# A change to a kernel

A Trainium2 kernel in raw Bass. Each change is traced through the code before it is run; then its result is given, and at the end why.

## The inputs

The reference program's inputs, by name, type and shape:

~~~text
x: float32 [16, 64, 256]
ctx_2048: float32 [16, 64, 256]
mask_BxS2_bk0: bool [16, 64]
L0_attn_Wq: float32 [256, 256]
L0_attn_Wk: float32 [256, 256]
L0_attn_Wv: float32 [256, 256]
L0_attn_Wo: float32 [256, 256]
L0_ffn_w_router: float32 [8, 256]
L0_ffn_wg: float32 [8, 640, 256]
L0_ffn_wu: float32 [8, 640, 256]
L0_ffn_wd: float32 [8, 256, 640]
L0_ffn_sg: float32 [2, 640, 256]
L0_ffn_su: float32 [2, 640, 256]
L0_ffn_sd: float32 [2, 256, 640]
L1_attn_Wq: float32 [256, 256]
L1_attn_Wk: float32 [256, 64]
L1_attn_Wv: float32 [256, 64]
L1_attn_Wo: float32 [256, 256]
L1_attn_lam: float32 [16]
L1_ffn_router_w: float32 [16, 256]
L1_ffn_expert_bias: float32 [16]
L1_ffn_gate_proj: float32 [16, 256, 224]
L1_ffn_up_proj: float32 [16, 256, 224]
L1_ffn_down_proj: float32 [16, 224, 256]
~~~

## The kernel

This version passes the check below. Parts that the changes do not touch are left out, as marked.

~~~python
from contextlib import ExitStack
import numpy as np
import concourse.bass as bass
from concourse import mybir
F32 = mybir.dt.float32
F32R = mybir.dt.float32r
BF16 = mybir.dt.bfloat16
U8 = mybir.dt.uint8
ALU = mybir.AluOpType
ACT = mybir.ActivationFunctionType
AX = mybir.AxisListType.X
P = 128
BATCH, SEQ, D = 16, 64, 256
TOKENS = BATCH * SEQ
TILES = TOKENS // P
C = D // P
B2 = P // SEQ
HEADS, HD = 16, 16
PAIRS = HEADS // 2
CH = HEADS // C
KV = 4
JP = 2
# ... lines 23 to 26 left out
SB, G4 = 4, 4
E0, SHARED0, I0, TOP0 = 8, 2, 640, 2
E1, I1, TOP1 = 16, 224, 4
# ... lines 30 to 32 left out
K_ID, K_COS, K_SIN0, K_SIN1, K_H16, K_B8, K_CAUSAL, K_TRI0, K_TRI1, K_ONE4, K_COS1 = (
    0, 128, 144, 160, 176, 184, 192, 256, 320, 576, 580)
K_ALL = 596
A_QK, A_V, A_O, A_R = 0, 512, 768, 1024
A_ALL = 1032
W_QK, W_V, W_O, W_R = 0, 320, 384, 640
W_ALL = 656
# ... lines 40 to 44 left out
        self.eng, self.sem, self.per_round = eng, sem, per_round
    def start(self, i, n=0):
        self.base, self.n = i * self.per_round, n
    def done(self, ins):
        ins.then_inc(self.sem, 1)
        self.n += 1
    def wait(self):
        self.eng.wait_ge(self.sem, self.base + self.n)
    def end(self):
        assert self.n == self.per_round, (self.n, self.per_round)
def bc(ap, axis, n):
    ap = ap.unsqueeze(axis)
    shape = list(ap.shape)
    shape[axis] = n
    return ap.broadcast_to(shape)
# ... lines 60 to 65 left out
        K = whole.enter_context(nc.sbuf_tensor("K", [P, K_ALL], F32))
        ps = whole.enter_context(nc.psum_tensor("ps", [P, 8, 512], F32))
# ... lines 68 to 98 left out
def attention0(nc, x, consts, w_attn, ctx_rows, ctx_cols, mask, X, xh, xl, K, ps, comb_dram):
    ctx = ExitStack()
    semaphores = []
    with ctx:
        def sb(name, shape, dt=F32):
            return ctx.enter_context(nc.sbuf_tensor("a_" + name, shape, dt))
        def slots(name, shape, dt=F32):
            return [sb(f"{name}{s}", shape, dt) for s in range(2)]
        def sem(name):
            semaphores.append(nc.alloc_semaphore("a_" + name))
            return semaphores[-1]
        W = sb("W", [P, C, A_ALL])
# ... lines 111 to 117 left out
        logits = sb("logits", [P, TILES, E0])
# ... lines 119 to 130 left out
        xt = slots("xt", [P, D])
        xn = slots("xn", [P, D])
        xT = slots("xT", [P, C, P])
        rot = slots("rot", [P, 512])
        qk = slots("qk", [P, 512])
# ... lines 136 to 141 left out
        PT = slots("PT", [P, PAIRS, P])
        aT = slots("aT", [P, C, P])
# ... lines 144 to 149 left out
        loaded = sem("loaded")
        ctx_loaded = [sem(f"ctx_loaded{s}") for s in range(2)]
        set_up = sem("set_up")
        bufs_set = sem("bufs_set")
# ... lines 154 to 169 left out
        kT_turned = sem("kT_turned")
# ... lines 171 to 173 left out
        shifted = sem("shifted")
# ... lines 175 to 178 left out
        pT_ready = [sem(f"pT_ready{h}") for h in range(2)]
        pv_ready = sem("pv_ready")
        aT_ready = sem("aT_ready")
# ... lines 182 to 191 left out
        logits_kept = sem("logits_kept")
# ... lines 193 to 198 left out
        ident = K[:, K_ID:K_ID + P]
# ... lines 200 to 257 left out
            def apply_norm(i, s, k):
                t = i * 2 + s
                dve.wait_ge(rstd_ready, i * 6 + 2 * k + s + 1)
                nc.vector.tensor_scalar(xn[s][:], xt[s][:], mv[s][:, 0:1], rstd[s][:], ALU.subtract, ALU.mult).then_inc(xn_ready, 1)
# ... lines 262 to 291 left out
            def keep_pT(i, s):
                dve.wait_ge(pT_turned[1], i * 2 + s + 1)
                nc.vector.tensor_copy(PT[s][:, 4:8, :], ps[:, 4 * s + 3, :].rearrange("p (h q) -> p h q", h=4)).then_inc(pT_ready[1], 1)
            def add_attention(i, s):
                t = i * 2 + s
                dve.wait_ge(attn_ready, i * 2 + s + 1)
                step.done(nc.vector.tensor_tensor(xt[s][:], ps[:, 4 * s + 2, 0:D], X[:, t, :], ALU.add))
                step.wait()
# ... lines 300 to 319 left out
            def low_part(i, s):
                t = i * 2 + s
                dve.wait_ge(xh_ready, i * 2 + s + 1)
                nc.vector.tensor_tensor(xl[:, :, bass.ds(t * P, P)], xT[s][:], xh[:, :, bass.ds(t * P, P)].bitcast(F32),
                                        ALU.subtract).then_inc(low_ready, 1)
# ... lines 325 to 377 left out
            def keep_xT(i, s, k):
                act.wait_ge(xn_turned, i * 6 + 2 * k + s + 1)
                nc.scalar.copy(xT[s][:], ps[:, 4 * s, 0:D].rearrange("p (c t) -> p c t", c=C)).then_inc(xT_ready, 1)
# ... lines 381 to 387 left out
            def keep_qT(i, s):
                act.wait_ge(qT_turned, i * 2 + s + 1)
                nc.scalar.copy(qT[s][:], ps[:, 4 * s, 0:D].rearrange("p (c t) -> p c t", c=C)).then_inc(qT_ready, 1)
            def exps(i, s):
                act.wait_ge(shifted, i * 2 + s + 1)
                nc.scalar.activation(e[s][:], e[s][:], ACT.Exp, scale=float(HD) ** -0.5).then_inc(exp_ready, 1)
            def keep_pT(i, s):
                act.wait_ge(pT_turned[0], i * 2 + s + 1)
                nc.scalar.copy(PT[s][:, 0:4, :], ps[:, 4 * s, :].rearrange("p (h q) -> p h q", h=4)).then_inc(pT_ready[0], 1)
            def keep_aT(i, s):
                act.wait_ge(pv_ready, i * 2 + s + 1)
                nc.scalar.copy(aT[s][:], ps[:, 4 * s + 1, 0:D].rearrange("p (c t) -> p c t", c=C)).then_inc(aT_ready, 1)
# ... lines 400 to 405 left out
            def high_part(i, s):
                t = i * 2 + s
                act.wait_ge(xT_ready, i * 6 + 4 + s + 1)
                nc.scalar.copy(xh[:, :, bass.ds(t * P, P)], xT[s][:]).then_inc(xh_ready, 1)
            def keep_logits(i, s):
                t = i * 2 + s
                act.wait_ge(logits_ready, i * 2 + s + 1)
                nc.scalar.copy(logits[:, t, :], ps[:, 4 * s + 1, 0:E0]).then_inc(logits_kept, 1)
# ... lines 414 to 442 left out
            def turn_xn(i, s, k):
                pe.wait_ge(xn_ready, i * 6 + 2 * k + s + 1)
                for c in range(C):
                    mm = nc.tensor.transpose(ps[:, 4 * s, c * P:(c + 1) * P], xn[s][:, c * P:(c + 1) * P], ident)
                mm.then_inc(xn_turned, 1)
# ... lines 448 to 557 left out
def experts(nc, tag, w_dram, comb_dram, chunks, per_body, hidden, w_slots, h_slots, X, xh, xl, K, ps, out):
# ... lines 559 to 568 left out
        row, end, of = j * P, (j + 1) * P, []
# ... lines 570 to 577 left out
    with ctx:
        def sb(name, shape, dt=F32):
            return ctx.enter_context(nc.sbuf_tensor(f"{tag}_{name}", shape, dt))
        def sem(name):
            semaphores.append(nc.alloc_semaphore(f"{tag}_{name}"))
            return semaphores[-1]
# ... lines 584 to 614 left out
        ident = K[:, K_ID:K_ID + P]
# ... lines 616 to 738 left out
        def _(pe):
# ... lines 740 to 791 left out
            for t in range(TILES):
                if t >= 4:
                    pe.wait_ge(x_added, t - 3)
                for c in range(C):
                    part = oT[c][t // 4][:, (t % 4) * P:(t % 4 + 1) * P]
# ... lines 797 to 799 left out
def attention1(nc, w_attn, ctx_rows, ctx_lhs, lam, bias, X, xh, xl, K, ps, ctx_dram, comb_dram):
    ctx = ExitStack()
    semaphores = []
    UNITS = B2 * JP
# ... lines 804 to 806 left out
    QROWS, KROWS = 96, 96 + G4
    RING = 4
# ... lines 809 to 815 stand in the diff
    VS = 64 + 8
    assert sorted(M_TURN + G_TURN) == list(range(TURNS))
    with ctx:
        def sb(name, shape, dt=F32):
            return ctx.enter_context(nc.sbuf_tensor("b_" + name, shape, dt))
        def slots(name, shape, dt=F32):
            return [sb(f"{name}{s}", shape, dt) for s in range(2)]
        def sem(name):
            semaphores.append(nc.alloc_semaphore("b_" + name))
            return semaphores[-1]
        W = sb("W", [P, C, W_ALL])
# ... lines 827 to 832 left out
        logits = sb("logits", [P, TILES, E1])
# ... lines 834 to 844 left out
        xt = [sb(f"xt{n}", [P, D]) for n in range(3)]
        xn = [sb(f"xn{n}", [P, D]) for n in range(3)]
        xT = [sb(f"xT{n}", [P, C, P]) for n in range(3)]
        rot = slots("rot", [P, 320])
        qk = slots("qk", [P, 320])
# ... lines 850 to 857 left out
        PT = slots("PT", [P, UNITS, 2, P])
        aT = slots("aT", [P, C, P])
        craw = sb("craw", [P, TILES, D])
        cmp = craw[:].rearrange("p t d -> p (t d)")[:, 0:TILES * E1 * E1]
        chigh = sb("chigh", [P, TILES, D], F32R)
        clow = sb("clow", [P, TILES, D], F32R)
        Q = slots("Q", [KROWS, SB, D], F32R)
        Cx = slots("Cx", [KROWS, SB, G4, D], F32R)
# ... lines 866 to 869 left out
        ret = slots("ret", [P, 2, D])
        rden = sb("rden", [P, D])
        selr = sb("selr", [P, 2, 64])
# ... lines 873 to 878 stand in the diff
        pool_step = sem("pool_step")
# ... lines 880 to 889 left out
        kT_turned = sem("kT_turned")
# ... lines 891 to 893 left out
        shifted = sem("shifted")
# ... lines 895 to 901 left out
        pT_ready = [sem(f"pT_ready{h}") for h in range(2)]
        pv_ready = sem("pv_ready")
        aT_ready = sem("aT_ready")
        attn_ready = sem("attn_ready")
        ctx_loaded = [sem(f"ctx_loaded{s}") for s in range(2)]
        ctx_high = sem("ctx_high")
        ctx_low = sem("ctx_low")
# ... lines 909 to 921 left out
        ret_ready = sem("ret_ready")
# ... lines 923 to 926 left out
        logits_kept = sem("logits_kept")
# ... lines 928 to 935 left out
        block = ctx.enter_context(nc.Block())
# ... lines 937 to 942 stand in the diff
            return at(t - 1), at(t), at(t + 1), at(t + 2)
# ... lines 944 to 948 left out
        def _(sp):
            sp.dma_start(W[:], w_attn).then_inc(loaded, 16)
# ... lines 951 to 955 left out
            def place_ctx(t, s):
                for n, part in enumerate((0, 1, 0)):
                    for g in range(G4):
                        rows = slice(32 * n + 8 * g, 32 * n + 8 * g + 8)
                        src = ctx_dram[part, t].rearrange("(b g r) n -> g r b n", b=SB, g=G4)[g]
# ... lines 961 to 982 left out
        def _(pool):
            step = Steps(pool, pool_step, POOL_STEPS)
            nc.gpsimd.memset(half[:], -0.5)
            for s in range(2):
                nc.gpsimd.memset(Vbd[s][:], 0.0)
# ... lines 988 to 995 stand in the diff
                n = 2 if k == 2 else s
                pool.wait_ge(var_ready[k], t + 1)
                nc.gpsimd.tensor_tensor(rstd[n][:], veps[n][:], half[:, 0:1], ALU.pow).then_inc(rstd_ready[k], 1)
            def differences(tile, b):
                t, s, _ = tile
                u = slice(b * JP, (b + 1) * JP)
                pool.wait_ge(w_ready, t * B2 + b + 1)
# ... lines 1003 to 1006 left out
                nc.gpsimd.tensor_tensor(d[s][:, u].rearrange("p u g k -> p (u g) k"), e4[:, :, 0], e4[:, :, 1],
                                        ALU.subtract).then_inc(diff_ready, 1)
            def normalise_diff(tile, b):
                t, s, _ = tile
                u = slice(b * JP, (b + 1) * JP)
                pool.wait_ge(relu_ready, t * B2 + b + 1)
# ... lines 1013 to 1043 stand in the diff
            for t in range(2 * LOOP_END - 1, TILES + 1):
                advance(*around(t))
        @block.vector
        def _(dve):
# ... lines 1048 to 1067 stand in the diff
                nc.vector.tensor_copy(seen[n][:], stats[n][:])
                steps.done(nc.vector.bn_aggr(mv[n][:], stats[n][:]))
                steps.wait()
                nc.vector.tensor_scalar(veps[n][:], mv[n][:, 1:2], EPS, None, ALU.add).then_inc(var_ready[k], 1)
            def apply_norm(t, n, k):
                dve.wait_ge(rstd_ready[k], t + 1)
                nc.vector.tensor_scalar(xn[n][:], xt[n][:], mv[n][:, 0:1], rstd[n][:], ALU.subtract, ALU.mult).then_inc(xn_ready[k], 1)
            def take(tile):
                t, s, _ = tile
                a1_steps.start(t)
                a1_steps.done(nc.vector.tensor_copy(xt[s][:], X[:, t, :]))
                a1_steps.wait()
# ... lines 1080 to 1087 stand in the diff
                sin = bc(K[:, K_SIN1:K_SIN1 + HD], 1, HEADS + KV).rearrange("p h (e d) -> p h e d", e=2)
                r4 = rot[s][:].rearrange("p (h e d) -> p h e d", e=2, d=HD // 2)
                a1_steps.done(nc.vector.tensor_tensor(r4, q4[:, :, ::-1, :], sin, ALU.mult))
                a1_steps.wait()
                nc.vector.tensor_tensor(qk[s][:], qk[s][:], rot[s][:], ALU.add).then_inc(rope_ready, 1)
# ... lines 1093 to 1107 stand in the diff
                eu = e[s][:, u].rearrange("p g h k -> p (g h) k")
                nc.vector.tensor_tensor(eu, sc, bc(m, 2, SEQ), ALU.subtract).then_inc(shifted, 1)
                if u == UNITS - 1:
                    a1_steps.end()
            def weights(tile, b):
# ... lines 1113 to 1123 left out
            def diff_sums(tile, b):
                t, s, _ = tile
                dve.wait_ge(relu_ready, t * B2 + b + 1)
                ds = dsum[s][:, b * JP * KV:(b + 1) * JP * KV]
                a2_steps.done(nc.vector.tensor_reduce(ds, d[s][:, b * JP:(b + 1) * JP].rearrange("p u g k -> p (u g) k"), AX, ALU.add))
                a2_steps.wait()
                a2_steps.done(nc.vector.tensor_scalar(ds, ds, 1e-6, None, ALU.add))
                a2_steps.wait()
                nc.vector.reciprocal(ds, ds).then_inc(dsum_ready, 1)
# ... lines 1133 to 1143 stand in the diff
                a2_steps.end()
            def low_q(tile):
# ... lines 1146 to 1148 left out
                rows = Q[s][64:96].rearrange("p b m -> p (b m)")
                nc.vector.tensor_tensor(rows, spread, rows.bitcast(F32), ALU.subtract).then_inc(q_low, 1)
            def maxima(tile, n):
                t, s, _ = tile
                b, c, h = n // (2 * C), n // 2 % C, n % 2
                dve.wait_ge(s_ready, t * SU + n + 1)
                nc.vector.tensor_reduce(smax[s][:, b, c, 2 * h:2 * h + 2], ps[:, FIRST + n % 2, :].rearrange("p (g n) -> p g n", g=2),
                                        AX, ALU.max, negate=True).then_inc(s_max, 1)
            def add_cross(tile):
# ... lines 1158 to 1166 stand in the diff
                normalise(c_steps, t, 2, 2)
                c_steps.done(nc.vector.tensor_copy(X[:, t, :], xt[2][:]))
                c_steps.end()
            def low_part(tile):
                t, s, _ = tile
# ... lines 1172 to 1262 stand in the diff
            for t in range(2 * LOOP_END - 1, TILES + 1):
                advance(*around(t))
            dve.wait_ge(logits_kept, TILES)
# ... lines 1266 to 1284 left out
            for n in range(2):
                nc.vector.tensor_copy(combT[:, n * 512:(n + 1) * 512], ps[0:E1, n, :]).then_inc(combT_ready, 1)
        @block.scalar
        def _(act):
            def keep_xT(t, n, k, bank):
                act.wait_ge(xn_turned[k], t + 1)
                nc.scalar.copy(xT[n][:], ps[:, bank, 0:D].rearrange("p (c t) -> p c t", c=C)).then_inc(xT_ready[k], 1)
            def place_v(tile):
                t, s, _ = tile
# ... lines 1294 to 1307 stand in the diff
                t, s, _ = tile
                act.wait_ge(shifted, t * UNITS + (b + 1) * JP)
                eb = e[s][:, b * JP:(b + 1) * JP].rearrange("p u g h k -> p (u g h k)")
                nc.scalar.activation(eb, eb, ACT.Exp, scale=SC).then_inc(exp_ready, 1)
            def relu(tile, b):
                t, s, _ = tile
                act.wait_ge(diff_ready, t * B2 + b + 1)
                db = d[s][:, b * JP:(b + 1) * JP].rearrange("p u g k -> p (u g k)")
                nc.scalar.activation(db, db, ACT.Relu).then_inc(relu_ready, 1)
# ... lines 1317 to 1327 stand in the diff
                if not isinstance(t, int) or t >= 2:
                    act.wait_ge(pvx_done, (t - 1) * GT)
                nc.scalar.copy(VT[s][:, :, :, 0:8], vraw[s][:].rearrange("p c (b j d) -> p (c b) j d", j=G4, d=8)).then_inc(vt_ready, 1)
            def high_q(tile):
                t, s, _ = tile
                act.wait_ge(q_spread, t + 1)
                nc.scalar.copy(Q[s][0:QROWS].rearrange("p b m -> p (b m)"),
                               ps[0:QROWS, FIRST:FIRST + 2, :].rearrange("p u n -> p (u n)")).then_inc(q_high, 1)
            def keep_max(tile, b):
                t, s, _ = tile
                act.wait_ge(turn_filled, t * TURNS + M_TURN[b] + 1)
                nc.scalar.copy(Q[s][QROWS:KROWS, b], ps[QROWS:KROWS, RETS + M_TURN[b] % 2, 0:D]).then_inc(turn_read, 1)
# ... lines 1340 to 1346 left out
            def keep_ret(tile):
                t, s, _ = tile
                act.wait_ge(pvx_done, (t + 1) * GT)
                nc.scalar.copy(ret[s][:], ps[:, OUT, :].rearrange("p (k m) -> p k m", k=2)).then_inc(ret_ready, 1)
            def high_part(tile):
                t, s, _ = tile
                act.wait_ge(xT_ready[2], t + 1)
                nc.scalar.copy(xh[:, :, bass.ds(t * P, P)], xT[2][:]).then_inc(xh_ready, 1)
# ... lines 1355 to 1418 stand in the diff
            for t in range(2 * LOOP_END - 1, TILES + 1):
                advance(*around(t))
            act.wait_ge(l_shifted, 1)
            nc.scalar.activation(scores[:], logits[:], ACT.Exp).then_inc(l_exp, 1)
        @block.tensor
        def _(pe):
            def turn_xn(t, n, k, bank):
                pe.wait_ge(xn_ready[k], t + 1)
                for c in range(C):
                    mm = nc.tensor.transpose(ps[:, bank, c * P:(c + 1) * P], xn[n][:, c * P:(c + 1) * P], ident)
                mm.then_inc(xn_turned[k], 1)
            def project(tile):
# ... lines 1431 to 1437 stand in the diff
                    for h in range(2):
# ... lines 1439 to 1454 stand in the diff
                    pe.wait_ge(qT_ready, t + 1)
                    pe.wait_ge(k_placed, t + 1)
                elif u == 1:
                    pe.wait_ge(v_placed, t + 1)
# ... lines 1459 to 1465 stand in the diff
                                 Kbd[s][:, b].rearrange("p h k -> p (h k)"), start=False, stop=True).then_inc(scored, 1)
            def turn_probs(tile, b):
                t, s, _ = tile
# ... lines 1469 to 1475 stand in the diff
                for b in range(B2):
# ... lines 1477 to 1483 stand in the diff
            def project_out(tile):
# ... lines 1485 to 1491 stand in the diff
                t, s, _ = tile
                pe.wait_ge(xn_ready[1], t + 1)
                for b in range(SB):
                    dst = ps[0:QROWS, FIRST + b // 2, b % 2 * D:(b % 2 + 1) * D]
                    mm = nc.tensor.matmul(dst, sel[:, b].rearrange("p n r -> p (n r)"), xn[s][:], start=True, stop=True)
                mm.then_inc(q_spread, 1)
            def first_scores(tile, n):
# ... lines 1499 to 1504 left out
                elif n >= 2:
                    pe.wait_ge(s_max, t * SU + n - 1)
                nc.tensor.matmul(ps[:, FIRST + n % 2, :], Q[s][0:QROWS, b, c * P:(c + 1) * P],
                                 Cx[s][0:QROWS, b, 2 * h:2 * h + 2, :].rearrange("p g n -> p (g n)"),
                                 start=True, stop=True).then_inc(s_ready, 1)
# ... lines 1510 to 1516 stand in the diff
                                          start=True, stop=True, tile_position=(0, QROWS))
                mm.then_inc(turn_filled, 1)
            def second_scores(tile, g):
                t, s, _ = tile
                pe.wait_ge(turn_read, t * TURNS + (M_TURN[g // G4] + 1 if g == 0 else G_TURN[g] - 1))
# ... lines 1522 to 1525 left out
            def weigh_ctx(tile, g):
# ... lines 1527 to 1532 left out
                for c in range(C):
                    v = VT[s][:, c * SB + block_of].rearrange("p j x -> p (j x)")[:, j * 64:(j + 1) * 64]
# ... lines 1535 to 1579 stand in the diff
                        if j == G4 - 1 and g < GT - 1:
                            turn_max(now, block_of + 1)
                        second_scores(now, g)
                        if j < 2 and block_of + 1 < SB:
# ... lines 1584 to 1634 stand in the diff
            for t in range(2 * LOOP_END - 1, TILES + 1):
# ... lines 1636 to 1655 left out
    for at, n in ((K_TRI0, E0), (K_TRI1, E1)):
# ... lines 1657 to 1659 left out
def kernel(x, ctx_2048, mask_BxS2_bk0, L0_attn_Wq, L0_attn_Wk, L0_attn_Wv, L0_attn_Wo, L0_ffn_w_router, L0_ffn_wg,
# ... lines 1661 to 1665 left out
    def rows(w):
# ... lines 1667 to 1704 left out
~~~

## The check

Each version is built for the chip and then run in the instruction-level simulator with its race detector on. The run must end, and the outputs must be finite and agree with the reference within bounds. A version can fail by a data race, a semaphore race, a deadlock, NaN or inf, wrong values, a read of memory that it has not written, or a refusal by the build. The simulator fills memory that was never written with NaN and refuses most reads of bytes that still belong to an earlier tile.

## Change 1, to the kernel above

~~~diff
--- before.py
+++ after.py
@@ -809,7 +809,6 @@
     A1_STEPS, A2_STEPS, C_STEPS, POOL_STEPS = 8, 11, 6, 2
     SU = SB * C * 2
     FIRST, RETS, OUT = 3, 5, 7
-    CB = 2
     M_TURN = [0] + [5 * b - 1 for b in range(1, SB)]
     G_TURN = [g + 1 + (g + 1) // G4 - (g == GT - 1) for g in range(GT)]
     TURNS = GT + SB
@@ -873,6 +872,7 @@
         loaded = sem("loaded")
         set_up = sem("set_up")
         bufs_set = sem("bufs_set")
+        c1_cleared = sem("c1_cleared")
         a1_step = sem("a1_step")
         a2_step = sem("a2_step")
         c_step = sem("c_step")
@@ -937,6 +937,7 @@
         ident = K[:, K_ID:K_ID + P]
         PAIR_LOOP = TILES // 2
         LOOP_END = PAIR_LOOP - 1
+        TURNED, QK, V, QTURNED, KTURNED, UNIT, PROBS, WEIGHED, PROJECTED = 1, 2, 1, 0, 2, (2, 1, 0, 2), (1, 0), 2, 0
         def at(t):
             return (t, t % 2, t // 2) if 0 <= t < TILES else None
         def around(t):
@@ -988,8 +989,7 @@
                 nc.gpsimd.memset(VT[s][:], 0.0).then_inc(vt_cleared, 1)
                 pool.wait_ge(vt_cleared, s + 1)
                 nc.gpsimd.memset(VT[s][:, :, :, 32:40], 1.0)
-                last = nc.gpsimd.memset(Cx[s][:].bitcast(F32), 0.0)
-            last.then_inc(bufs_set, 1)
+            nc.gpsimd.memset(Cx[0][:].bitcast(F32), 0.0).then_inc(bufs_set, 1)
             pool.wait_ge(bufs_set, 1)
             def rsqrt(tile, k):
                 t, s, _ = tile
@@ -1013,31 +1013,23 @@
                 pool.wait_ge(dsum_ready, t * B2 + b + 1)
                 db = d[s][:, u].rearrange("p u g k -> p (u g) k")
                 nc.gpsimd.tensor_tensor(db, db, bc(dsum[s][:, b * JP * KV:(b + 1) * JP * KV], 2, SEQ), ALU.mult).then_inc(probs_ready, 1)
-            def second_half(a, c):
-                step.start(a[0])
-                differences(a, 0)
-                if c is not None:
-                    rsqrt(c, 2)
-                differences(a, 1)
-                for b in range(B2):
-                    normalise_diff(a, b)
-                step.end()
-            def start_up():
-                rsqrt(at(0), 0)
-                second_half(at(0), None)
-                rsqrt(at(1), 0)
-                rsqrt(at(0), 1)
-            def advance(done, now, next1, next2):
-                if next1 is not None:
-                    second_half(next1, done)
-                elif done is not None:
+            def advance(done, now, attn, head):
+                if done is not None:
                     rsqrt(done, 2)
-                if next2 is not None:
-                    rsqrt(next2, 0)
-                if next1 is not None:
-                    rsqrt(next1, 1)
-            start_up()
-            advance(*around(0))
+                if attn is not None:
+                    step.start(attn[0])
+                    for b in range(B2):
+                        differences(attn, b)
+                if head is not None:
+                    rsqrt(head, 0)
+                if attn is not None:
+                    for b in range(B2):
+                        normalise_diff(attn, b)
+                    step.end()
+                    rsqrt(attn, 1)
+            rsqrt(at(0), 0)
+            for t in (-1, 0):
+                advance(*around(t))
             with pool.Fori(1, LOOP_END) as i:
                 advance(*odd_step(i))
                 advance(*even_step(i))
@@ -1048,20 +1040,12 @@
             a1_steps = Steps(dve, a1_step, A1_STEPS)
             a2_steps = Steps(dve, a2_step, A2_STEPS)
             c_steps = Steps(dve, c_step, C_STEPS)
-            dve.wait_ge(loaded, 64)
-            dve.wait_ge(bufs_set, 1)
+            nc.vector.memset(Cx[1][:].bitcast(F32), 0.0).then_inc(c1_cleared, 1)
             nc.vector.tensor_copy(idb[:], ident).then_inc(set_up, 1)
             nc.vector.tensor_copy(causal[:], K[:, K_CAUSAL:K_CAUSAL + SEQ]).then_inc(set_up, 1)
             nc.vector.tensor_copy(sel[:], bc(ident.rearrange("p (b r) -> p b r", b=SB), 2, 3)).then_inc(set_up, 1)
             nc.vector.tensor_copy(selr[:].rearrange("p q (h r) -> p q h r", h=2),
                                   ident.rearrange("p (h q r) -> p q h r", h=2, q=2)).then_inc(set_up, 1)
-            for s in range(2):
-                for b in range(SB):
-                    one = K[QROWS:KROWS, K_ONE4:K_ONE4 + G4]
-                    ins = nc.vector.tensor_copy(Cx[s][QROWS:KROWS, b], bc(one, 2, D))
-                ins.then_inc(bufs_set, 1)
-            dve.wait_ge(ctx_high, 1)
-            nc.vector.tensor_tensor(clow[:], craw[:], chigh[:].bitcast(F32), ALU.subtract).then_inc(ctx_low, 1)
             def normalise(steps, t, n, k):
                 steps.done(nc.vector.bn_stats(stats[n][:], xt[n][:]))
                 steps.wait()
@@ -1080,8 +1064,9 @@
                 normalise(a1_steps, t, s, 0)
             def rope(tile):
                 t, s, _ = tile
+                a1_steps.start(t, 3)
                 dve.wait_ge(qk_ready, t + 1)
-                src = ps[:, 1, 0:320]
+                src = ps[:, QK, 0:320]
                 nc.vector.tensor_tensor(qk[s][:].rearrange("p (h d) -> p h d", d=HD), src.rearrange("p (h d) -> p h d", d=HD),
                                         bc(K[:, K_COS1:K_COS1 + HD], 1, HEADS + KV), ALU.mult)
                 q4 = src.rearrange("p (h e d) -> p h e d", e=2, d=HD // 2)
@@ -1093,15 +1078,15 @@
             def place_k(tile):
                 t, s, _ = tile
                 dve.wait_ge(kT_turned, t + 1)
-                kT = ps[0:SEQ, 1, 0:P].rearrange("p (b k) -> p b k", b=B2)
+                kT = ps[0:SEQ, KTURNED, 0:P].rearrange("p (b k) -> p b k", b=B2)
                 nc.vector.tensor_tensor(Kbd[s][:], bc(kT, 2, BLK), bc(bc(K[0:SEQ, K_B8:K_B8 + BLK], 1, B2), 3, SEQ),
                                         ALU.mult).then_inc(k_placed, 1)
             def shift(tile, u):
                 t, s, _ = tile
-                if u == 2:
-                    a1_steps.start(t, A1_STEPS - 2)
+                if u == 0:
+                    a1_steps.start(t, A1_STEPS - UNITS)
                 dve.wait_ge(scored, t * UNITS + u + 1)
-                sc = ps[:, u % 3, :].rearrange("p (h k) -> p h k", k=SEQ)
+                sc = ps[:, UNIT[u], :].rearrange("p (h k) -> p h k", k=SEQ)
                 m = mx[s][:, u * BLK:(u + 1) * BLK]
                 a1_steps.done(nc.vector.tensor_reduce(m, sc, AX, ALU.max))
                 a1_steps.wait()
@@ -1133,11 +1118,11 @@
             def keep_pT(tile):
                 t, s, _ = tile
                 dve.wait_ge(pT_turned[1], t + 1)
-                nc.vector.tensor_copy(PT[s][:, 2:4].rearrange("p u g q -> p (u g q)"), ps[:, 0, :]).then_inc(pT_ready[1], 1)
+                nc.vector.tensor_copy(PT[s][:, 2:4].rearrange("p u g q -> p (u g q)"), ps[:, PROBS[1], :]).then_inc(pT_ready[1], 1)
             def add_attention(tile):
                 t, s, _ = tile
                 dve.wait_ge(attn_ready, t + 1)
-                a2_steps.done(nc.vector.tensor_tensor(xt[s][:], ps[:, 1, 0:D], xt[s][:], ALU.add))
+                a2_steps.done(nc.vector.tensor_tensor(xt[s][:], ps[:, PROJECTED, 0:D], xt[s][:], ALU.add))
                 a2_steps.wait()
                 normalise(a2_steps, t, s, 1)
                 nc.vector.tensor_copy(X[:, t, :], xt[s][:])
@@ -1158,9 +1143,9 @@
                 t, s, _ = tile
                 c_steps.start(t)
                 dve.wait_ge(ret_spread, t + 1)
-                c_steps.done(nc.vector.reciprocal(rden[:], ps[:, CB, D:2 * D]))
+                c_steps.done(nc.vector.reciprocal(rden[:], ps[:, OUT, D:2 * D]))
                 c_steps.wait()
-                c_steps.done(nc.vector.tensor_tensor(xt[2][:], ps[:, CB, 0:D], rden[:], ALU.mult))
+                c_steps.done(nc.vector.tensor_tensor(xt[2][:], ps[:, OUT, 0:D], rden[:], ALU.mult))
                 c_steps.wait()
                 c_steps.done(nc.vector.tensor_tensor(xt[2][:], xt[2][:], X[:, t, :], ALU.add))
                 c_steps.wait()
@@ -1172,91 +1157,76 @@
                 dve.wait_ge(xh_ready, t + 1)
                 nc.vector.tensor_tensor(xl[:, :, bass.ds(t * P, P)], xT[2][:], xh[:, :, bass.ds(t * P, P)].bitcast(F32),
                                         ALU.subtract).then_inc(low_ready, 1)
-            def first_half(a):
-                apply_norm(a[0], a[1], 0)
-                rope(a)
-                place_k(a)
-                for u in range(2):
-                    shift(a, u)
-            def start_up():
-                take(at(0))
-                first_half(at(0))
-                for u in range(2, UNITS):
-                    shift(at(0), u)
-                for b in range(B2):
-                    weights(at(0), b)
-                for b in range(B2):
-                    diff_sums(at(0), b)
-                keep_pT(at(0))
-                take(at(1))
-                add_attention(at(0))
-                apply_norm(0, 0, 1)
-                first_half(at(1))
-                low_q(at(0))
-                for n in range(2 * C):
-                    maxima(at(0), n)
-            def advance(done, now, next1, next2):
-                if next1 is not None:
-                    shift(next1, 2)
+            def first_norm(tile):
+                take(tile)
+                apply_norm(tile[0], tile[1], 0)
+            def advance(done, now, attn, head):
+                if done is not None:
+                    add_cross(done)
+                if now is not None:
+                    low_q(now)
+                if attn is not None:
+                    place_k(attn)
+                if done is not None:
+                    apply_norm(done[0], 2, 2)
+                if now is not None:
+                    for n in range(4):
+                        maxima(now, n)
+                if attn is not None:
+                    shift(attn, 0)
+                    shift(attn, 1)
+                if done is not None:
+                    low_part(done)
                 if now is not None:
                     for n in range(4, 6):
                         maxima(now, n)
-                if next1 is not None:
-                    shift(next1, 3)
-                    weights(next1, 0)
+                if attn is not None:
+                    shift(attn, 2)
+                    shift(attn, 3)
                 if now is not None:
                     for n in range(6, 8):
                         maxima(now, n)
-                if next1 is not None:
-                    weights(next1, 1)
-                if done is not None:
-                    add_cross(done)
-                    apply_norm(done[0], 2, 2)
-                if next1 is not None:
-                    diff_sums(next1, 0)
+                if attn is not None:
+                    weights(attn, 0)
                 if now is not None:
                     for n in range(8, 10):
                         maxima(now, n)
-                if next1 is not None:
-                    diff_sums(next1, 1)
+                if attn is not None:
+                    weights(attn, 1)
+                if head is not None:
+                    take(head)
                 if now is not None:
                     for n in range(10, 12):
                         maxima(now, n)
-                if done is not None:
-                    low_part(done)
-                if next1 is not None:
-                    keep_pT(next1)
-                if next2 is not None:
-                    take(next2)
+                if attn is not None:
+                    diff_sums(attn, 0)
+                if head is not None:
+                    apply_norm(head[0], head[1], 0)
+                if attn is not None:
+                    diff_sums(attn, 1)
                 if now is not None:
-                    for n in range(12, 14):
+                    for n in range(12, SU):
                         maxima(now, n)
-                if next1 is not None:
-                    add_attention(next1)
-                if next1 is not None:
-                    apply_norm(next1[0], next1[1], 1)
-                if next2 is not None:
-                    apply_norm(next2[0], next2[1], 0)
-                if now is not None:
-                    for n in range(14, SU):
-                        maxima(now, n)
-                if next1 is not None:
-                    low_q(next1)
-                if next2 is not None:
-                    rope(next2)
-                if next1 is not None:
-                    for n in range(2):
-                        maxima(next1, n)
-                if next2 is not None:
-                    place_k(next2)
-                if next1 is not None:
-                    for n in range(2, 4):
-                        maxima(next1, n)
-                if next2 is not None:
-                    for u in range(2):
-                        shift(next2, u)
-            start_up()
-            advance(*around(0))
+                if attn is not None:
+                    keep_pT(attn)
+                    add_attention(attn)
+                    apply_norm(attn[0], attn[1], 1)
+                if head is not None:
+                    rope(head)
+            first_norm(at(0))
+            dve.wait_ge(bufs_set, 1)
+            dve.wait_ge(c1_cleared, 1)
+            for s in range(2):
+                for b in range(SB):
+                    one = K[QROWS:KROWS, K_ONE4:K_ONE4 + G4]
+                    ins = nc.vector.tensor_copy(Cx[s][QROWS:KROWS, b], bc(one, 2, D))
+                ins.then_inc(bufs_set, 1)
+            dve.wait_ge(ctx_high, 1)
+            nc.vector.tensor_tensor(clow[:], craw[:], chigh[:].bitcast(F32), ALU.subtract).then_inc(ctx_low, 1)
+            dve.wait_ge(loaded, 64)
+            rope(at(0))
+            for t in (-1, 0):
+                advance(*around(t))
             with dve.Fori(1, LOOP_END) as i:
                 advance(*odd_step(i))
                 advance(*even_step(i))
@@ -1294,14 +1264,14 @@
                 act.wait_ge(v_ready, t + 1)
                 for h in range(2):
                     at = slice(h * SEQ, (h + 1) * SEQ)
-                    src = ps[at, 2, 0:B2 * 2 * HD].rearrange("p (b g d) -> p b g d", b=B2, g=2)
+                    src = ps[at, V, 0:B2 * 2 * HD].rearrange("p (b g d) -> p b g d", b=B2, g=2)
                     ins = nc.scalar.copy(Vbd[s][at, :, :, h * HD:(h + 1) * HD], src)
                 ins.then_inc(v_placed, 1)
             def keep_qT(tile):
                 t, s, _ = tile
                 act.wait_ge(qT_turned, t + 1)
                 for h in range(2):
-                    src = ps[h * SEQ:(h + 1) * SEQ, 0, 0:D].rearrange("p (j b q) -> p b j q", j=JP, b=B2)
+                    src = ps[h * SEQ:(h + 1) * SEQ, QTURNED, 0:D].rearrange("p (j b q) -> p b j q", j=JP, b=B2)
                     ins = nc.scalar.copy(qT[s][:, :, :, h, :], src)
                 ins.then_inc(qT_ready, 1)
             def exps(tile, b):
@@ -1317,11 +1287,11 @@
             def keep_pT(tile):
                 t, s, _ = tile
                 act.wait_ge(pT_turned[0], t + 1)
-                nc.scalar.copy(PT[s][:, 0:2].rearrange("p u g q -> p (u g q)"), ps[:, 1, :]).then_inc(pT_ready[0], 1)
+                nc.scalar.copy(PT[s][:, 0:2].rearrange("p u g q -> p (u g q)"), ps[:, PROBS[0], :]).then_inc(pT_ready[0], 1)
             def keep_aT(tile):
                 t, s, _ = tile
                 act.wait_ge(pv_ready, t + 1)
-                nc.scalar.copy(aT[s][:], ps[:, 2, 0:D].rearrange("p (c t) -> p c t", c=C)).then_inc(aT_ready, 1)
+                nc.scalar.copy(aT[s][:], ps[:, WEIGHED, 0:D].rearrange("p (c t) -> p c t", c=C)).then_inc(aT_ready, 1)
             def copy_v(tile):
                 t, s, use = tile
                 act.wait_ge(ctx_loaded[s], (use + 1) * 16)
@@ -1355,64 +1325,49 @@
             def keep_logits(tile):
                 t, s, _ = tile
                 act.wait_ge(logits_ready, t + 1)
-                nc.scalar.copy(logits[:, t, :], ps[:, CB, 0:E1]).then_inc(logits_kept, 1)
-            def first_half(a):
-                keep_xT(a[0], a[1], 0, 0)
-                place_v(a)
-                keep_qT(a)
-                copy_v(a)
-            def start_up():
-                first_half(at(0))
-                for b in range(B2):
-                    exps(at(0), b)
-                for b in range(B2):
-                    relu(at(0), b)
-                keep_pT(at(0))
-                keep_aT(at(0))
-                first_half(at(1))
-                high_q(at(0))
-                keep_max(at(0), 0)
-            def advance(done, now, next1, next2):
+                nc.scalar.copy(logits[:, t, :], ps[:, OUT, 0:E1]).then_inc(logits_kept, 1)
+            def advance(done, now, attn, head):
+                if now is not None:
+                    high_q(now)
+                if attn is not None:
+                    keep_qT(attn)
+                if done is not None:
+                    keep_xT(done[0], 2, 2, OUT)
+                    high_part(done)
+                    keep_logits(done)
+                if now is not None:
+                    keep_max(now, 0)
                 for g in range(GT):
                     if now is not None:
                         if g % G4 == G4 - 1 and g < GT - 1:
                             keep_max(now, (g + 1) // G4)
                         x_exp(now, g)
-                    if done is not None:
-                        if g == 6:
-                            keep_xT(done[0], 2, 2, CB)
-                            high_part(done)
-                        if g == 7:
-                            keep_logits(done)
-                    if next1 is not None:
-                        if g in (0, 2):
-                            exps(next1, g // 2)
-                        if g in (4, 5):
-                            relu(next1, g - 4)
-                        if g == 6:
-                            keep_pT(next1)
+                    if attn is not None:
+                        if g in (1, 3):
+                            exps(attn, g // 2)
+                        if g in (7, 8):
+                            relu(attn, g - 7)
                         if g == 9:
-                            keep_aT(next1)
-                        if g == 13:
-                            high_q(next1)
-                    if next2 is not None:
+                            keep_pT(attn)
                         if g == 11:
-                            keep_xT(next2[0], next2[1], 0, 0)
+                            keep_aT(attn)
+                    if head is not None:
                         if g == 12:
-                            place_v(next2)
+                            keep_xT(head[0], head[1], 0, TURNED)
                         if g == 14:
-                            keep_qT(next2)
+                            place_v(head)
                 if now is not None:
                     keep_ret(now)
-                if next1 is not None:
-                    keep_max(next1, 0)
-                if next2 is not None:
-                    copy_v(next2)
+                if head is not None:
+                    copy_v(head)
             act.wait_ge(craw_loaded, 16)
             nc.scalar.copy(chigh[:], craw[:]).then_inc(ctx_high, 1)
             act.wait_ge(bufs_set, 3)
-            start_up()
-            advance(*around(0))
+            keep_xT(0, 0, 0, TURNED)
+            place_v(at(0))
+            copy_v(at(0))
+            for t in (-1, 0):
+                advance(*around(t))
             with act.Fori(1, LOOP_END) as i:
                 advance(*odd_step(i))
                 advance(*even_step(i))
@@ -1431,7 +1386,7 @@
                 t, s, _ = tile
                 pe.wait_ge(xT_ready[0], t + 1)
                 for c in range(C):
-                    mm = nc.tensor.matmul(ps[:, 1, 0:320], xT[s][:, c, :], W[:, c, W_QK:W_QK + 320],
+                    mm = nc.tensor.matmul(ps[:, QK, 0:320], xT[s][:, c, :], W[:, c, W_QK:W_QK + 320],
                                           start=(c == 0), stop=(c == C - 1))
                 mm.then_inc(qk_ready, 1)
                 for b in range(B2):
@@ -1439,16 +1394,16 @@
                         rows = slice(h * SEQ, (h + 1) * SEQ)
                         for c in range(C):
                             wv = W[:, c, W_V:W_V + KV * HD].rearrange("p (n h d) -> p n h d", h=2, d=HD)[:, :, h, :]
-                            dst = ps[rows, 2, b * 2 * HD:(b + 1) * 2 * HD].rearrange("p (n d) -> p n d", d=HD)
+                            dst = ps[rows, V, b * 2 * HD:(b + 1) * 2 * HD].rearrange("p (n d) -> p n d", d=HD)
                             mm = nc.tensor.matmul(dst, xT[s][:, c, b * SEQ:(b + 1) * SEQ], wv, start=(c == 0), stop=(c == C - 1))
                 mm.then_inc(v_ready, 1)
             def turn_qk(tile):
                 t, s, _ = tile
                 pe.wait_ge(rope_ready, t + 1)
                 for j in range(JP):
-                    mm = nc.tensor.transpose(ps[:, 0, j * P:(j + 1) * P], qk[s][:, j * P:(j + 1) * P], ident)
+                    mm = nc.tensor.transpose(ps[:, QTURNED, j * P:(j + 1) * P], qk[s][:, j * P:(j + 1) * P], ident)
                 mm.then_inc(qT_turned, 1)
-                nc.tensor.transpose(ps[0:SEQ, 1, 0:P], qk[s][:, D:D + SEQ], ident).then_inc(kT_turned, 1)
+                nc.tensor.transpose(ps[0:SEQ, KTURNED, 0:P], qk[s][:, D:D + SEQ], ident).then_inc(kT_turned, 1)
             def score(tile, u):
                 t, s, _ = tile
                 if u == 0:
@@ -1459,7 +1414,7 @@
                 elif u == 3:
                     pe.wait_ge(shifted, t * UNITS + 1)
                 b, j = u // JP, u % JP
-                bank = ps[:, u % 3, :]
+                bank = ps[:, UNIT[u], :]
                 nc.tensor.matmul(bank.rearrange("p (h k) -> p h k", k=SEQ), idb[:], bc(causal[:], 1, BLK),
                                  start=True, stop=False)
                 nc.tensor.matmul(bank, qT[s][:, b, j].rearrange("p h q -> p (h q)"),
@@ -1469,7 +1424,7 @@
                 pe.wait_ge(probs_ready, t * B2 + b + 1)
                 for n in range(4):
                     part = d[s][:, b * JP + n // 2, 2 * (n % 2):2 * (n % 2) + 2].rearrange("p g k -> p (g k)")
-                    mm = nc.tensor.transpose(ps[:, 1 - b, n * P:(n + 1) * P], part, ident)
+                    mm = nc.tensor.transpose(ps[:, PROBS[b], n * P:(n + 1) * P], part, ident)
                 mm.then_inc(pT_turned[b], 1)
             def weigh_values(tile):
                 t, s, _ = tile
@@ -1477,7 +1432,7 @@
                     pe.wait_ge(pT_ready[b], t + 1)
                     for n in range(4):
                         j, g, r = n // 2, n % 2, 32 * n
-                        dst = ps[r:r + 32, 2, 0:D].rearrange("p (h b q) -> p b h q", h=2, b=B2)[:, b]
+                        dst = ps[r:r + 32, WEIGHED, 0:D].rearrange("p (h b q) -> p b h q", h=2, b=B2)[:, b]
                         mm = nc.tensor.matmul(dst, Vbd[s][:, b, g, :], PT[s][:, b * JP + j, g, :].rearrange("p (h q) -> p h q", h=2),
                                               start=True, stop=True, tile_position=(0, r))
                 mm.then_inc(pv_ready, 1)
@@ -1485,7 +1440,7 @@
                 t, s, _ = tile
                 pe.wait_ge(aT_ready, t + 1)
                 for c in range(C):
-                    mm = nc.tensor.matmul(ps[:, 1, 0:D], aT[s][:, c, :], W[:, c, W_O:W_O + D],
+                    mm = nc.tensor.matmul(ps[:, PROJECTED, 0:D], aT[s][:, c, :], W[:, c, W_O:W_O + D],
                                           start=(c == 0), stop=(c == C - 1))
                 mm.then_inc(attn_ready, 1)
             def spread_q(tile):
@@ -1510,7 +1465,7 @@
             def turn_max(tile, b):
                 t, s, _ = tile
                 pe.wait_ge(s_max, t * SU + (b + 1) * 2 * C)
-                if b > 0 or not (isinstance(t, int) and t == 0):
+                if b > 0:
                     pe.wait_ge(turn_read, t * TURNS + M_TURN[b] - 1)
                 for c in range(C):
                     mm = nc.tensor.matmul(ps[QROWS:KROWS, RETS + M_TURN[b] % 2, c * P:(c + 1) * P], smax[s][:, b, c, :], ident,
@@ -1535,45 +1490,41 @@
                     mm = nc.tensor.matmul(ps[r:r + 64, OUT, at:at + D], v, PX[g % RING][:, c, :], start=(j == 0 and c == 0),
                                           stop=(j == G4 - 1 and c == C - 1), tile_position=(0, r))
                 mm.then_inc(pvx_done, 1)
-            def spread_ret(tile, free):
+            def spread_ret(tile):
                 t, s, _ = tile
                 pe.wait_ge(ret_ready, t + 1)
-                if free is not None:
-                    pe.wait_ge(shifted, free)
                 for q in range(2):
                     for k in range(2):
-                        mm = nc.tensor.matmul(ps[64 * k:64 * k + 64, CB, q * D:(q + 1) * D], selr[:, q], ret[s][:, k],
+                        mm = nc.tensor.matmul(ps[64 * k:64 * k + 64, OUT, q * D:(q + 1) * D], selr[:, q], ret[s][:, k],
                                               start=True, stop=True, tile_position=(0, 64 * k))
                 mm.then_inc(ret_spread, 1)
             def route(tile):
                 t, s, _ = tile
                 pe.wait_ge(xT_ready[2], t + 1)
                 for c in range(C):
-                    mm = nc.tensor.matmul(ps[:, CB, 0:E1], xT[2][:, c, :], W[:, c, W_R:W_R + E1],
+                    mm = nc.tensor.matmul(ps[:, OUT, 0:E1], xT[2][:, c, :], W[:, c, W_R:W_R + E1],
                                           start=(c == 0), stop=(c == C - 1))
                 mm.then_inc(logits_ready, 1)
-            def second_half(a):
-                for u in range(2, UNITS):
-                    score(a, u)
-                for b in range(B2):
-                    turn_probs(a, b)
-                weigh_values(a)
-                project_out(a)
-            def first_half(a):
-                turn_xn(a[0], a[1], 0, 0)
-                project(a)
-                turn_qk(a)
-                for u in range(2):
-                    score(a, u)
-            def start_up():
-                first_half(at(0))
-                second_half(at(0))
-                first_half(at(1))
-                spread_q(at(0))
-                for n in range(2 * C):
-                    first_scores(at(0), n)
-                turn_max(at(0), 0)
-            def advance(done, now, next1, next2):
+            def advance(done, now, attn, head):
+                if done is not None:
+                    spread_ret(done)
+                if attn is not None:
+                    turn_qk(attn)
+                if now is not None:
+                    spread_q(now)
+                if done is not None:
+                    turn_xn(done[0], 2, 2, OUT)
+                if now is not None:
+                    for n in range(2 * C):
+                        first_scores(now, n)
+                if done is not None:
+                    route(done)
+                if attn is not None:
+                    score(attn, 0)
+                if now is not None:
+                    turn_max(now, 0)
+                if attn is not None:
+                    score(attn, 1)
                 for g in range(GT):
                     block_of, j = g // G4, g % G4
                     if now is not None:
@@ -1584,51 +1535,31 @@
                             for n in range(2):
                                 first_scores(now, 2 * C * (block_of + 1) + 2 * j + n)
                         if g == 2 and done is not None:
-                            pe.wait_ge(ret_ready, done[0] + 1)
+                            pe.wait_ge(logits_kept, done[0] + 1)
                         if g >= 2:
                             weigh_ctx(now, g - 2)
-                    if done is not None:
-                        if g == 3:
-                            spread_ret(done, None if next1 is None else next1[0] * UNITS + 3)
-                        if g == 6:
-                            turn_xn(done[0], 2, 2, CB)
-                        if g == 7:
-                            route(done)
-                    if next1 is not None:
-                        if g < 2:
-                            score(next1, 2 + g)
-                        if g in (6, 8):
-                            turn_probs(next1, g // 2 - 3)
-                        if g == 9:
-                            if done is not None:
-                                pe.wait_ge(logits_kept, done[0] + 1)
-                            weigh_values(next1)
-                        if g == 10:
-                            project_out(next1)
-                        if g == 13:
-                            spread_q(next1)
-                        if g >= 14:
-                            for n in range(2):
-                                first_scores(next1, 2 * (g - 14) + n)
-                    if next2 is not None:
+                    if attn is not None:
+                        if g in (1, 2):
+                            score(attn, g + 1)
+                        if g in (9, 10):
+                            turn_probs(attn, g - 9)
                         if g == 11:
-                            turn_xn(next2[0], next2[1], 0, 0)
-                        if g == 12:
-                            project(next2)
-                        if g == 14:
-                            turn_qk(next2)
+                            weigh_values(attn)
+                    if head is not None and g == 12:
+                        turn_xn(head[0], head[1], 0, TURNED)
+                    if attn is not None and g == 12:
+                        project_out(attn)
+                    if head is not None and g == 13:
+                        project(head)
                 if now is not None:
                     for g in range(GT - 2, GT):
                         weigh_ctx(now, g)
-                if next1 is not None:
-                    turn_max(next1, 0)
-                if next2 is not None:
-                    for u in range(2):
-                        score(next2, u)
             pe.wait_ge(loaded, 64)
             pe.wait_ge(set_up, 4)
-            start_up()
-            advance(*around(0))
+            turn_xn(0, 0, 0, TURNED)
+            project(at(0))
+            for t in (-1, 0):
+                advance(*around(t))
             with pe.Fori(1, LOOP_END) as i:
                 advance(*odd_step(i))
                 advance(*even_step(i))
~~~

### Trace

1. The hunks, in order.
- `CB` goes. Semaphore `c1_cleared` comes. Bank names TURNED 1, QK 2, V 1, QTURNED 0, KTURNED 2, UNIT (2,1,0,2), PROBS (1,0), WEIGHED 2, PROJECTED 0 come.
- GpSimd clears only `Cx[0]`, and its `advance` is reordered.
- VectorE clears `Cx[1]`; its early waits on `loaded` and `bufs_set` move down; `rope` gains `a1_steps.start(t, 3)`; its `advance` is rewritten.
- ScalarE and TensorE get new banks and orders. The cross output, `turn_xn(done)` and `route` move from bank 2 to OUT = 7. `turn_max` loses its wait for b = 0, and `spread_ret` loses `free`.
- The start-up is now `for t in (-1, 0)` on all four compute engines.

2. Trips. `around(-1)` gives (None, None, at(0), at(1)). `around(0)` gives (None, 0, 1, 2). The Fori covers t = 1..4, then range(5, 9) runs 5..8. At t = 6 head is None, at 7 attn is None, and at 8 only done = 7 remains. Each tile passes once through head, attn, now and done; tile 0's head part is done by hand on each engine.

3. Setup. Do the copies from `K` need `loaded`? `attention1` has no consts argument, and `K` is the kernel-wide tensor that attention0 already used. `take(at(0))` reads `X`, also from before. `dve.wait_ge(loaded, 64)` still stands before `rope` and the first `weights`.

4. `Cx[1]`. The VectorE memset increments `c1_cleared`, and `dve.wait_ge(c1_cleared, 1)` precedes the copies of ones. Can a ctx DMA land in `Cx[1]` before the memset? SP's waits are left out. The DMA source `ctx_dram[part, t]` with part 1 holds data derived from `clow`, made after that wait and signalled by `ctx_low`, so for part 1 the chain likely carries the memset with it; the part 0 DMAs rest on SP's waits. `bufs_set` goes 1 (GpSimd), then 2 and 3 (VectorE, after waiting for 1), so wait 1 and ScalarE's wait 3 are unambiguous.

5. Start-up cycle? VectorE's `first_norm` waits for `rstd_ready[0]`; GpSimd gives it after its own memsets. ScalarE makes `chigh` before waiting for `bufs_set` 3. VectorE then makes `clow`, and `rope(at(0))` follows. ScalarE's `copy_v(at(0))` needs only the ctx DMA. No cycle appears.

6. Step counts. `take` gives 1 + 2 = 3, rope starts at 3 and reaches 4, and `shift` starts at 8 − 4 = 4 and ends at 8, equal to A1_STEPS. `shift(attn, 3)` precedes `take(head)`, so rounds do not interleave. `add_cross` gives 3 + 2 + 1 = 6. GpSimd's two differences stay within one round of 2, though their inner lines are left out.

7. Bank 0 over a step. `turn_qk` writes it after `rope_ready`; on VectorE the earlier reads, `keep_pT` and `add_attention` of the previous tile, precede that rope. `score(2)` writes after `qT_ready`, waited at u = 0. `turn_probs(1)` follows `probs_ready`, which descends from all four shifts. `project_out` follows `weigh_values`, which waited for `pT_ready[1]`.

8. Bank 1. `score(1)` waits for `v_placed`. `turn_probs(0)` follows shift 1. `turn_xn(head)` at g = 12 follows `pT_ready[0]`, waited at g = 11. `project`'s V part waits for `xT_ready[0]`, ScalarE's read of TURNED.

9. Bank 2. K turned follows rope's reads; `score(0)` waits for `k_placed`; `score(3)` waits for `shifted` t*4+1, the read of unit 0. `weigh_values` follows shift 3. `project(head)` at g = 13 follows `aT_ready`, waited by `project_out` at g = 12. The PSUM rule in the Trainium skill, that two engines must not meet in a bank and quadrant, is kept.

10. Bank 7 now serves both done and now. `spread_ret` waits for `ret_ready`; `turn_xn(done)` waits for `xn_ready[2]`, after both VectorE reads; `route` waits for `xT_ready[2]`. Could `weigh_ctx(now, 0)` start before the logits are read? At g = 2, `pe.wait_ge(logits_kept, done[0] + 1)` comes before it. Nothing else writes OUT.

11. Removed `turn_read` wait for b = 0. Turn 20t reuses the bank of turn 20t − 2. For t ≥ 1 `spread_ret(done)` ran earlier on TensorE after `ret_ready`, and ScalarE issues `keep_ret` after every `x_exp` of that tile on a strict FIFO. For t = 0 no earlier turn exists.

12. `spread_q` now comes at the head of the step, writing banks 3 and 4. Are all old maxima read? It waits for `xn_ready[1]` of now, which VectorE issued in the previous step after maxima 12..15.

13. Deadlock walk, middle step. TensorE: spread_ret, turn_qk, spread_q, turn_xn(done), first_scores 0..3, route. VectorE: add_cross, low_q, place_k, apply_norm(2), maxima 0..3. ScalarE: high_q, keep_qT, keep_xT, high_part, keep_logits, keep_max(0). Each wait meets something already issued; first_scores 3 needs maxima 0 and 1.

14. Loop of g. Shift 2 needs `score(2)` at g = 1, after first_scores 7, which needs maxima 0..5; VectorE did 4 and 5 before shift 2. `turn_max(1)` at g = 3 needs maxima 6, 7, after shift 3, whose score is at g = 2. `exps` at g = 1 and 3 feed `weights`. `turn_max(2)` at g = 7 needs maxima 8..11, all ahead of diff_sums(0). `relu` at 7 and 8 feeds diff_sums; first_scores 12, 13 at g = 8 need only maxima up to 11. GpSimd's `rsqrt(head, 0)` needs `take`, issued before diff_sums.

15. Tail of the loop. `turn_probs` at 9 and 10 follows first_scores 14 and 15, so VectorE finishes maxima 15 before keep_pT; `turn_max(3)` at 11 has its 16. keep_aT at 11, project_out at 12, keep_xT(head) at 12, project at 13 and place_v at 14 chain forward. `copy_v(head)` needs `pvx_done` (now+1)*16, given by the two final `weigh_ctx`.

16. SBUF slots. `take(head)` and `apply_norm(head, 0)` reuse now's slot: `xn[s]` was read by `spread_q(now)`, which precedes the awaited `s_ready`. `xT[2]` is rewritten after `xn_ready[2]`, after the previous `low_part` on VectorE, and after the previous `keep_logits` for `route`. `Vbd`, `Kbd`, `PT` and `ret` are rewritten two tiles later, behind their readers. `smax[s]` likewise.

17. Weighing. No fault was found. The riskiest new access is the sharing of bank 7 between the finishing tile and `weigh_ctx(now, 0)`, closed by the `logits_kept` wait at g = 2. The residual risk is in SP's omitted waits and the omitted heads of `first_scores` and `weigh_ctx`. The forecast is a pass.

Verdict before the run: it passes the check (chance of passing: 83 in 100).

### Result

The version passed the check.

## Why change 1 passed

A near version failed with a data race:

~~~text
RaceCondition: Single-core race (core 0)
WRITE(b_Cx1) without proper synchronization with prior op WRITE(b_Cx1) which is DVE instruction #556, but this WRITE is only synchronized with DVE instructions through #555.
Prior Instruction I-3542 : DVE Memset out=[dt.float32@b_Cx1_set:[[4096, 100], [1, 4096]]] mode=Const constant=0  update:S[b_c1_cleared]++1
Current Instruction I-3389 :  PL Memset out=[dt.float32@b_Cx1_set:[[4096, 100], [1, 4096]]] mode=Const constant=0  update:S[b_bufs_set]++1
~~~

From that version to this one:

~~~diff
--- before.py
+++ after.py
@@ -990,6 +990,5 @@
                 pool.wait_ge(vt_cleared, s + 1)
                 nc.gpsimd.memset(VT[s][:, :, :, 32:40], 1.0)
-                last = nc.gpsimd.memset(Cx[s][:].bitcast(F32), 0.0)
-            last.then_inc(bufs_set, 1)
+            nc.gpsimd.memset(Cx[0][:].bitcast(F32), 0.0).then_inc(bufs_set, 1)
             pool.wait_ge(bufs_set, 1)
             def rsqrt(tile, k):
~~~

`Cx[1]` is the easiest place to break, because its clearing moves to a second engine. VectorE now opens with `nc.vector.memset(Cx[1][:].bitcast(F32), 0.0).then_inc(c1_cleared, 1)`, and GpSimd never waits for `c1_cleared`. The order holds because GpSimd clears only the other slot: `nc.gpsimd.memset(Cx[0][:].bitcast(F32), 0.0).then_inc(bufs_set, 1)`. Each slot has one clearing engine, and `dve.wait_ge(bufs_set, 1)` with `dve.wait_ge(c1_cleared, 1)` precedes the copies of ones into both.

The near version kept `last = nc.gpsimd.memset(Cx[s][:].bitcast(F32), 0.0)` inside `for s in range(2)`, so GpSimd cleared slot 1 as well. Its message names exactly that pair: the `DVE Memset` I-3542 updating `b_c1_cleared`, and the `PL Memset` I-3389 updating `b_bufs_set`, both on `b_Cx1`. Both write zero, yet nothing orders them. The rule comes from the message: two engines' writes of the same bytes need proper synchronization between them, even when the values agree. The kernel before the change had the GpSimd memsets alone, and VectorE waited for `bufs_set` before touching `Cx`.

The reused PSUM banks hold by waits such as `pe.wait_ge(logits_kept, done[0] + 1)` before `weigh_ctx(now, 0)` in bank 7. What removing that wait would do was not run.

On a chip. No chip run of this version is shown, and a pass in the simulator leaves that open.

The trace in hindsight. The forecast was right. Steps 1 and 4 decided the `Cx` part: GpSimd clears only `Cx[0]`, VectorE clears `Cx[1]`, and both signals are awaited. Steps 7 to 12 closed the bank reuse and steps 13 to 15 the wait order. Step 4 rested on a guess for SP, whose waits are left out, when it took `part` 1 of `ctx_dram` to come from `clow`. Step 6 left the inner lines of `differences` open, and step 17 named the omitted heads of `first_scores` and `weigh_ctx`. The pass settles these doubts for the simulator. Step 17 called bank 7 the riskiest access; the near run shows that a double clear of `Cx[1]` was another way to fail.

To carry over. When a buffer's clearing moves to another engine, check that the old engine's memset of that slot is gone or ordered with the new one, and that the first later writer is ordered after each clearing engine's memset of the bytes it writes. Two unordered writes of the same zero still fail the race check.
